# A change to a kernel

A Trainium2 kernel in raw Bass. Each change is traced through the code before it is run; then its result is given, and at the end why.

## The inputs

From the reference program:

~~~python
kernel_name = 'mk_adaln_d1_jaxref_r2_01b6d6'
~~~

The reference program's inputs, by name, type and shape:

~~~text
L0_attn_x: float32 [8, 1024, 512]
L0_attn_Wq: float32 [512, 512]
L0_attn_bq: float32 [512]
L0_attn_Wk: float32 [512, 512]
L0_attn_Wv: float32 [512, 512]
L0_attn_bv: float32 [512]
L0_attn_Wo: float32 [512, 512]
L0_attn_bo: float32 [512]
L0_attn_lna_w: float32 [512]
L0_attn_lnc_w: float32 [32]
L0_attn_lnd_w: float32 [32]
L0_attn_Wlq: float32 [32, 32]
L0_attn_blq: float32 [32]
L0_attn_Wlk: float32 [32, 32]
L0_attn_blk: float32 [32]
L0_attn_Wlv: float32 [32, 32]
L0_attn_blv: float32 [32]
L0_attn_temp: float32 []
L0_attn_threshold: float32 []
L0_attn_factor: float32 []
L0_ffn_weight: float32 [512, 512]
L0_ffn_bias: float32 [512]
L0_c: float32 [8, 512]
L0_wmod: float32 [512, 3072]
~~~

## The kernel

This version passes the check below. Parts that the changes do not touch are left out, as marked.

~~~python
from contextlib import ExitStack
import concourse.bass as bass
from concourse import mybir
F32 = mybir.dt.float32
F32R = mybir.dt.float32r
BF16 = mybir.dt.bfloat16
FP8 = mybir.dt.float8e4
ALU = mybir.AluOpType
ACT = mybir.ActivationFunctionType
AX = mybir.AxisListType.X
B, T, D = 8, 1024, 512
HEADS, HD, E, ITERS = 16, 32, 16, 3
P = 128
NC = D // P
TILES = 4
GROUPS = B * T // (P * TILES)
QB = 32
NB = D // QB
# ... lines 19 to 26 stand in the diff
def fold_slot(b, k):
    return 56 + k if b == B else 8 * b - 5 + k
FOLDS = {fold_slot(b, k): (b, k) for b in range(1, B + 1) for k in range(NC)}
def build(nc, x, xh, WqT, WkT, WvT, WoT, bo, lna, BDs, rows, columns, masks, w, cT, wmod, ident, out):
    mod_dram = nc.dram_tensor("mod_scratch", (ROWS, B, D), F32, kind="Internal").ap()
    xg = x.rearrange("b (g p j) d -> (b g) p j d", p=P, j=TILES)
    og = out.rearrange("b (g p j) d -> (b g) p j d", p=P, j=TILES)
    with ExitStack() as ctx:
        def sb(name, shape, dt=F32):
            return ctx.enter_context(nc.sbuf_tensor(name, shape, dt))
        def sem(name):
            return ctx.enter_context(nc.semaphore(name))
        X1 = sb("X1", [P, XSLOTS, TILES, D])
        U = sb("U", [P, 2, TILES, D])
        DD = sb("DD", [P, TILES, D])
        Q8 = sb("Q8", [P, 2, HALF, D], FP8)
# ... lines 43 to 47 left out
        Wd = sb("Wd", [P, NC, D])
        G = sb("G", [P, D], F32R)
# ... lines 50 to 59 stand in the diff
        ss = sb("ss", [P, TILES])
        sd = sb("sd", [P, 2, TILES])
        eps = sb("eps", [P, 1])
# ... lines 63 to 65 left out
        amax = sb("amax", [P, 2, HALF * NB])
        idf = sb("idf", [P, P])
        Wb = sb("Wb", [P, NC, D])
        msp = sb("msp", [P, 5, D])
        row_bc = sb("row_bc", [P, D])
        xs = sb("xs", [P, D])
        hs = sb("hs", [P, D])
# ... lines 73 to 76 left out
        LNC, LND, BLK, BLV, BQ, BV, TEMP, THR, FAC, GM, BO, BIAS = 0, 1, 2, 3, 4, 8, 12, 13, 14, 16, 20, 24
        aux = sb("aux", [P, 8])
# ... lines 79 to 84 left out
        early, late = (sb(n, [P, 4, D]) for n in ("early", "late"))
# ... lines 86 to 95 left out
        odd, att = (sb(n, [P, D]) for n in ("odd", "att"))
# ... lines 97 to 100 left out
        MODS = (2, 5, 4, 3, 1, 0)
# ... lines 102 to 108 stand in the diff
        Wplain = [Wd[:, n, :] for n in range(NC)]
        gate_sign = sb("gate_sign", [P, NC * B])
        cTs = sb("cTs", [P, NC, B])
        cE = sb("cE", [P, NC, B])
        ps = ctx.enter_context(nc.psum_tensor("ps", [P, 8, D], F32))
        XT_BANK, Y_BANK, W_BANK = 0, 2, 4
        ba, bb = ps[:, 6, :], ps[:, 7, :]
        own = ps[:, 5, :]
        s64 = own[:, 0:64].rearrange("p (h n) -> p h n", h=2)
        inv = own[:, 64:128].rearrange("p (h n) -> p h n", h=2)
        rsp, lmax, ksum, qrs = own[:, 128:128 + TILES], own[:, 144:160], own[:, 160:176], own[:, 176:192]
        def by_column(a):
            return a.rearrange("p (n b) -> p n b", b=B)
        sign, size = by_column(gate_sign[:]), by_column(own[:, 352:384])
# ... lines 123 to 172 stand in the diff
        @block.sync
        def _(sp):
            def mod_row(buf, b, which, signal):
# ... lines 176 to 184 stand in the diff
                sp.dma_start(X1[:, g % XSLOTS, :, :], xg[g]).then_inc(x_in[g % XSLOTS], 16)
            def store(g, j0, j1):
                sp.wait_ge(o_done, TILES * g + j1)
# ... lines 188 to 194 stand in the diff
            load_x(1)
# ... lines 196 to 234 stand in the diff
                    mod_row(sb_bc[:, b % 2, :], b, SB, sb_in[b % 2])
                if 1 <= t and t + 5 < GROUPS:
                    load_x(t + 5)
                if t == 11:
                    sp.wait_ge(lg_mm, 4 * ITERS)
# ... lines 240 to 249 stand in the diff
                if i != g % XSLOTS:
                    sp.wait_ge(stored[i], 16 * len(range(i, GROUPS, XSLOTS)))
# ... lines 252 to 256 left out
            sp.wait_ge(stored[g % XSLOTS], 16 * (len(range(g % XSLOTS, GROUPS, XSLOTS)) + 2))
            sp.wait_ge(head_stored, 16 * B)
# ... lines 259 to 281 stand in the diff
                    pool.wait_ge(c_rows, 1)
                else:
                    pool.wait_ge(c_in[b % 2], 16 * ((b + 1) // 2))
# ... lines 285 to 296 left out
            def scale_weights(b, dst, c0=0, c1=NC):
# ... lines 298 to 303 left out
                    pool.wait_ge(wt_mm, NC * b)
# ... lines 305 to 323 stand in the diff
            act.dma_start(col[:], columns).then_inc(vec_in, 16)
# ... lines 325 to 328 left out
            def chunked(bank):
                return bank.rearrange("p (c r) -> p c r", c=NC)
# ... lines 331 to 343 left out
            def normalise(g, h):
                if h == 0:
                    act.wait_ge(nm_done, g + 1)
# ... lines 347 to 361 stand in the diff
                    A.activation(unused[:, j % 2, :], X1[:, g % XSLOTS, j, :], ACT.Identity,
                                 accum_out=total[:, j:j + 1]).then_inc(sum_done, 1)
            def deviations(g, h):
                if h == 0:
                    act.wait_ge(sum_done, TILES * g + TILES)
                    A.activation(negm[:, g % 2, :], total[:], ACT.Identity, scale=-1.0 / D).then_inc(mean_done, 1)
                    act.wait_ge(mean_done, g + 1)
                for j in range(HALF * h, HALF * (h + 1)):
                    if h == 1:
                        act.wait_ge(ss_done, TILES * g + j - 1)
                    A.activation(unused[:, j % 2, :], X1[:, g % XSLOTS, j, :], ACT.Square, bias=negm[:, g % 2, j:j + 1],
                                 accum_out=ss[:, j:j + 1]).then_inc(ss_done, 1)
                if h == 1:
                    act.wait_ge(ss_done, TILES * g + TILES)
                    A.activation(sd[:, g % 2, :], ss[:], ACT.Sqrt, scale=1.0 / D, bias=eps[:]).then_inc(sd_done, 1)
# ... lines 377 to 402 left out
            def head_work(q):
# ... lines 404 to 408 left out
                elif q == 3:
# ... lines 410 to 416 stand in the diff
                    for c in range(NC):
                        a = A.activation(vT[:, c, :], ba[:, c * P:(c + 1) * P], ACT.Identity,
                                         bias=col[:, BV + c:BV + c + 1])
# ... lines 420 to 423 left out
                elif q == AFTER + 2:
                    act.wait_ge(attT_mm, 1)
                    A.copy(attT, chunked(ba)).then_inc(attT_cp, 1)
                elif q == AFTER + 5:
                    norm_std(2)
# ... lines 429 to 455 stand in the diff
            for q in range(LAST):
# ... lines 457 to 460 left out
                if q == 0:
                    deviations(1, 1)
# ... lines 463 to 502 stand in the diff
                m.then_inc(signal, 1)
            def weight_turn(b, k, bank):
# ... lines 505 to 509 left out
                for c in range(NC):
# ... lines 511 to 542 stand in the diff
            def product(n):
                b = n // (2 * TILES)
                bank = ps[:, Y_BANK + n % 2, :]
# ... lines 546 to 556 stand in the diff
                pe.wait_ge(xh_done, n + 1)
# ... lines 558 to 582 left out
            def attend(i, o):
                if o == 0:
                    pe.wait_ge(q_ready, i + 1)
                    pe.wait_ge(kT_ready, i + 1)
# ... lines 587 to 593 stand in the diff
                        pe.wait_ge(dn_step, 1)
# ... lines 595 to 642 left out
            def head_work(q):
                i, o = pass_of(q)
                if i is not None:
                    attend(i, o)
# ... lines 647 to 652 stand in the diff
                elif q == 4:
# ... lines 654 to 675 left out
                elif q == AFTER + 10:
                    pe.wait_ge(sxl_done, 1)
                    pe.wait_ge(wt_low, NC * (B + 1))
                    for k in range(NC):
                        M(bb, SH[:, k, :], WH[:, 0, k, :], start=k == 0, stop=False)
# ... lines 681 to 693 stand in the diff
                    transposes(q + 1)
# ... lines 695 to 704 left out
        def _(dve):
            W_ = nc.vector
            TT, TS, STT, RED, REC = (W_.tensor_tensor, W_.tensor_scalar, W_.scalar_tensor_tensor,
                                     W_.tensor_reduce, W_.reciprocal)
            chain = [0]
            def link(ins):
                ins.then_inc(dve_step, 1)
                chain[0] += 1
                dve.wait_ge(dve_step, chain[0])
            def blocks(a):
                return a.rearrange("p j (n k) -> p (j n) k", k=QB)
# ... lines 716 to 718 left out
            link(TS(cE[:], cE[:], 1.0, None, ALU.add))
# ... lines 720 to 726 stand in the diff
            def quantise_scales(src, nblk):
                top, scale, inverse = (own[:, n:n + nblk] for n in (192, 224, 256))
                link(RED(top, blocks(src), AX, ALU.max, apply_absolute_value=True))
                link(TS(scale, top, 64.0 / 7.5, 64e-30, ALU.mult, ALU.max))
                link(REC(inverse, scale))
            def quantise_values(src, q8, nblk):
                scale, inverse = (own[:, n:n + nblk] for n in (224, 256))
                blk, q = blocks(src), blocks(q8)
                link(TT(q, blk, wide(inverse), ALU.mult, saturate=False))
                return TT(blk, q, wide(scale), ALU.mult)
            def temperatures():
# ... lines 738 to 745 left out
                TT(t1, t0, no, ALU.add).then_inc(t_ok, 1)
                dve.wait_ge(t_sqrt, 1)
                link(REC(rs, rs))
# ... lines 749 to 755 stand in the diff
                link(TT(size, size, sign, ALU.mult))
                W_.tensor_copy(TA[:, :, dst, :], size).then_inc(dve_step, 1)
# ... lines 758 to 763 stand in the diff
                               cE[:].unsqueeze(3).to_broadcast([P, NC, B, E])).then_inc(c_heads, 1)
                dve.wait_ge(vec_in, 32)
                temperatures()
                for i in range(2):
                    link(RED(lsm[:, i:i + 1], lrow[:, i, 0:HD], AX, ALU.add))
                    link(TS(lsm[:, i:i + 1], lsm[:, i:i + 1], 1.0 / HD, None, ALU.mult))
                    TS(lrow[:, i, :], lrow[:, i, :], lsm[:, i:i + 1], None, ALU.subtract).then_inc(rows_ok, 1)
# ... lines 771 to 777 stand in the diff
                    hi, lo = (LR[n:n + 1, r, :].rearrange("p (c f) -> p c f", c=NC) for n in (0, 32))
                    W_.tensor_copy(hi, row).then_inc(lrow_done, 1)
                    dve.wait_ge(lrow_done, 2 * r + 1)
                    TT(lo, row, hi.bitcast(F32), ALU.subtract).then_inc(lrow_done, 1)
            def centre_diagonals():
# ... lines 783 to 789 left out
                W_.memset(dn[:, 4:5], 0.0).then_inc(bd_done, 1)
            def first_modulate():
# ... lines 792 to 810 stand in the diff
                return a.unsqueeze(2).to_broadcast([P, HEADS, HD])
            def chunked(bank):
                return bank.rearrange("p (c r) -> p c r", c=NC)
# ... lines 814 to 883 left out
            def head_work(q):
# ... lines 885 to 887 left out
                if q == 0:
# ... lines 889 to 903 stand in the diff
                elif q == 4:
# ... lines 905 to 909 left out
                elif q == 8:
                    dve.wait_ge(q_mm, 1)
                    STT(qT, chunked(bb), float(HD) ** -0.25,
                        col[:, BQ:BQ + 4].unsqueeze(2).to_broadcast([P, NC, P]),
# ... lines 914 to 938 stand in the diff
                    dve.wait_ge(y_done, n - 1)
# ... lines 940 to 948 left out
            def scales(g):
                dve.wait_ge(sd_done, g + 1)
                REC(rsp, sd[:, g % 2, :]).then_inc(rs_done, 1)
                REC(rstd[:, g % 2, :], sd[:, g % 2, :]).then_inc(rs_done, 1)
                dve.wait_ge(rs_done, 2 * g + 2)
                TT(nmr[:, g % 2, :], negm[:, g % 2, :], rsp, ALU.mult).then_inc(nm_done, 1)
            def maxima(g, h):
                if g == 0 and h == 0:
                    dve.wait_ge(h_first, 1)
                else:
# ... lines 959 to 970 stand in the diff
                if g > 0:
                    dve.wait_ge(xt_done, TILES * (g - 1) + HALF * (h + 1))
                dve.wait_ge(q_done, 2 * g + h + 1)
                TT(blocks(DD[:, HALF * h:HALF * (h + 1), :]), blocks(Q8[:, h]), wide(s64[:, h, :]),
                   ALU.mult).then_inc(xd_done, 1)
            def add_tile(n):
                g, j = divmod(n, TILES)
                dve.wait_ge(y_done, n + 1)
# ... lines 979 to 1001 stand in the diff
            for k in range(NC):
# ... lines 1003 to 1008 stand in the diff
                if q >= 1:
# ... lines 1010 to 1031 stand in the diff
def kernel(L0_attn_x, L0_attn_Wq, L0_attn_bq, L0_attn_Wk, L0_attn_Wv, L0_attn_bv, L0_attn_Wo, L0_attn_bo,
# ... lines 1033 to 1043 left out
    odd = (r // E) % 2
# ... lines 1045 to 1072 left out
~~~

## The check

Each version is built for the chip and then run in the instruction-level simulator with its race detector on. The run must end, and the outputs must be finite and agree with the reference within bounds. A version can fail by a data race, a semaphore race, a deadlock, NaN or inf, wrong values, a read of memory that it has not written, or a refusal by the build. The simulator fills memory that was never written with NaN and refuses most reads of bytes that still belong to an earlier tile. The race detector takes semaphore waits and drains, with what follows from them, as order. Queue order serves between TensorE's matmuls and transposes, except in the row-tile case below; on another engine it does not order a compute instruction's write after an earlier compute instruction's read, whatever the distance. It also counts as data races, when nothing orders them, two engines on one PSUM bank and 32-partition quadrant, reads included; two matmuls from different row tiles of one tiling mode into one bank and quadrant; and two Pool instructions in which different Q7 cores both read or both write the same 16 partitions, the cores being counted from each operand's start partition. A wait on an engine's compute instruction covers its earlier compute instructions. Most reads of SBUF or PSUM bytes last written under another tensor's name are refused, padding included.

## Change 1, to the kernel above

~~~diff
--- before.py
+++ after.py
@@ -19,8 +19,8 @@
 EPS = 1e-5
 HALF = 2
 XSLOTS = 6
-V, C, SB, GB, GBIAS, GA = range(6)
-ROWS = 6
+GBIAS, V, GB, GA, C, SB = range(6)
+COLUMNS, ROWS = 4, 6
 LAST = TILES * GROUPS
 BEGIN, PERIOD = 9, 15
 AFTER = BEGIN + 2 * PERIOD + 12
@@ -50,10 +50,11 @@
         pick = sb("pick", [P, B], F32R)
         onesr = sb("onesr", [P, P], F32R)
         LR = sb("LR", [P, 2, D], F32R)
-        v_bc = sb("v_bc", [P, 2, D])
+        v_bc = sb("v_bc", [P, D])
         c_bc = sb("c_bc", [P, 2, D])
         sb_bc = sb("sb_bc", [P, 2, D])
-        TA = sb("TA", [P, NC, ROWS, B])
+        TA = sb("TA", [P, NC, COLUMNS, B])
+        s32 = sb("s32", [P, 2, NB * HALF])
         bn = sb("bn", [P, 6])
         total = sb("total", [P, TILES])
         negm = sb("negm", [P, 2, TILES])
@@ -102,7 +103,10 @@
         Wv, Wk, Wo = early, late, early
         mod_w = (X1[:, 3, :, :], X1[:, 4, :, :], X1[:, 5, :, :], U[:, 1, :, :], early[:], late[:])
         cH = hs[:].rearrange("p (k r) -> p k r", k=NC)
-        mod_rows = msp[0:ROWS * B, 2, :]
+        gate_rows = [msp[0:B, n, :] for n in (0, 1)]
+        column_rows = msp[0:COLUMNS * B, 2, :]
+        sb_rows, c_rows_all = msp[0:B, 3, :], msp[0:B, 0, :]
+        bo_bc, gate_tmp = att[:], odd[:]
         Wfirst = [Wb[:, n, :] for n in range(NC)]
         Wsecond = [odd[:], att[:], sq[:, 0, :], sq[:, 1, :]]
         Wscaled = Wfirst
@@ -123,50 +127,64 @@
         def mods(i):
             return by_column(bb[:, 32 * i:32 * i + 32])
         blq_out = bb[:, 200:201]
-        V_BANK, V0_BANK, V1_BANK, C_BANK, S_BANK, GBIAS_BANK = 0, 6, 4, 2, 3, 6
+        V_BANK, GATE_ROWS, COLUMN_ROWS, C_BANK, S_BANK, LATE_ROWS = 0, 6, 1, 2, 3, 7
         CA_BANK, SA_BANK = 6, 4
         W_FIRST_BANKS = (4, 0, 1, 6)
         x_in = [sem(f"x_in{i}") for i in range(XSLOTS)]
         stored = [sem(f"stored{i}") for i in range(XSLOTS)]
-        v_in = [sem(f"v_in{i}") for i in range(2)]
+        x_added = [sem(f"x_added{i}") for i in range(XSLOTS)]
         c_in = [sem(f"c_in{i}") for i in range(2)]
         sb_in = [sem(f"sb_in{i}") for i in range(2)]
-        wmod_in = [sem(f"wmod_in{i}") for i in range(6)]
+        wmod_in = [sem(f"wmod_in{i}") for i in range(7)]
         (x1_done, sum_done, mean_done, ss_done, sd_done, rs_done, nm_done, z_done, u_done, h_done, am_done,
          s_done, iv_done, q_done, xd_done, xt_done, xh_done, xl_done, y_done, o_done) = (sem(n) for n in (
              "x1_done", "sum_done", "mean_done", "ss_done", "sd_done", "rs_done", "nm_done", "z_done",
              "u_done", "h_done", "am_done", "s_done", "iv_done", "q_done", "xd_done", "xt_done",
              "xh_done", "xl_done", "y_done", "o_done"))
         (c_loaded, small_in, w_in, vec_in, mk_in, bd_in, xs_in, lna_in, bo_in, wq_in, wk_in, wv_in, wo_in,
-         scratch_out, msp2_in, head_stored, cleared, zeroed, dve_step) = (sem(n) for n in (
+         msp2_in, head_stored, cleared, dve_step) = (sem(n) for n in (
              "c_loaded", "small_in", "w_in", "vec_in", "mk_in", "bd_in", "xs_in", "lna_in", "bo_in", "wq_in", "wk_in",
-             "wv_in", "wo_in", "scratch_out", "msp2_in", "head_stored", "cleared", "zeroed", "dve_step"))
-        (v_col, gb_col, c_col, s_col, c_heads, v_mm, c_mm, s_mm, gbias_mm, rows_mm, v_rows, c_rows,
-         s_rows, rows_cp, picked, g_rows, x1_first, u_first, h_first) = (sem(n) for n in (
-             "v_col", "gb_col", "c_col", "s_col", "c_heads", "v_spread", "c_spread", "s_spread", "gbias_mm",
-             "rows_mm", "v_rows", "c_rows", "s_rows", "rows_cp", "picked", "g_rows",
-             "x1_first", "u_first", "h_first"))
+             "wv_in", "wo_in", "msp2_in", "head_stored", "cleared", "dve_step"))
+        (ga_mm, c_mm, s_mm, rows_mm, rows_cp, gate_mm, v_row, c_rows, s_rows, gb_col, rows_turned, columns_cp,
+         columns_out, sb_out, c_out, g_rows, u_first, h_first, c_heads, xd1_done, s32_done) = (
+            sem(n) for n in (
+                "ga_mm", "c_mm", "s_mm", "rows_mm", "rows_cp", "gate_mm", "v_row", "c_rows", "s_rows", "gb_col",
+                "rows_turned", "columns_cp", "columns_out", "sb_out", "c_out", "g_rows", "u_first",
+                "h_first", "c_heads", "xd1_done", "s32_done"))
         bd_done, hs_sa = sem("bd_done"), sem("hs_sa")
         (exp_c, silu_done, mod_mm, wd_done, wscaled, wt_mm,
          wt_high, wt_low, var_done, std_done, hs_done, hT_mm, hT_cp, q_mm, k_mm, vv_mm, q_ready, kT_ready,
          vT_ready, rows_ok, blq_mm, blq_cp, lrow_done, t_ok, t_sqrt, qc_mm, kc_mm, vn_mm, kv_mm, qc_cp, kc_sq, vn_cp, vq_mm,
          lvar_done, lstd_done, kn_done, knT_mm, knT_cp, lg_mm, sub_done, ex_done, eT_done, pv_mm,
-         ai_done, aiT_mm, dsum_done, dsum_mm, stop_done, attT_mm, attT_cp, proj_mm, sxd_done, sxT_mm,
+         ai_done, aiT_mm, dsum_done, dsum_mm, attT_mm, attT_cp, proj_mm, sxd_done, sxT_mm,
          sxh_cp, sxl_done, sy_mm, head_out) = (sem(n) for n in (
              "exp_c", "silu_done", "mod_mm", "wd_done", "wscaled", "wt_mm", "wt_high", "wt_low", "var_done", "std_done", "hs_done", "hT_mm",
              "hT_cp", "q_mm", "k_mm", "v_mm", "q_ready", "kT_ready", "vT_ready", "rows_ok", "blq_mm", "blq_cp", "lrow_done",
              "t_ok", "t_sqrt", "qc_mm", "kc_mm", "vn_mm", "kv_mm", "qc_cp", "kc_sq", "vn_cp", "vq_mm",
              "lvar_done", "lstd_done", "kn_done", "knT_mm", "knT_cp", "lg_mm", "sub_done", "ex_done",
-             "eT_done", "pv_mm", "ai_done", "aiT_mm", "dsum_done", "dsum_mm", "stop_done", "attT_mm",
+             "eT_done", "pv_mm", "ai_done", "aiT_mm", "dsum_done", "dsum_mm", "attT_mm",
              "attT_cp", "proj_mm", "sxd_done", "sxT_mm", "sxh_cp", "sxl_done", "sy_mm", "head_out"))
         (ksum_done, lrs_done, lg_done, lmax_done, esum_done, einv_done, diff_done, keep_done, att_done,
-         prev_done, dn_step) = (sem(n) for n in (
+         dn_step) = (sem(n) for n in (
              "ksum_done", "lrs_done", "lg_done", "lmax_done", "esum_done", "einv_done", "diff_done",
-             "keep_done", "att_done", "prev_done", "dn_step"))
+             "keep_done", "att_done", "dn_step"))
         block = ctx.enter_context(nc.Block())
         def due(q, lead):
             g, r = divmod(q + lead, TILES)
             return g if r == 0 and 0 <= g < GROUPS else None
+        def additions(g):
+            return g // XSLOTS + (g % XSLOTS >= 2)
+        NORMAL = {2: (3, 3), 3: (6, 6), 4: (8, 9)}
+        DEVIATE = {2: (2, 2), 3: (5, 5), 4: (7, 7)}
+        SUM = {2: (1, 1), 3: (4, 4), 4: (5, 6)}
+        def halves(q, early, lead):
+            done = [(g, h) for g, slots in early.items() for h in range(2) if slots[h] == q]
+            for h in range(2):
+                g = due(q, lead - h)
+                if g is not None and g > 4:
+                    done.append((g, h))
+            return done
+        FILLING = 3
         def pass_of(q):
             i, o = divmod(q - BEGIN, PERIOD)
             return (i, o) if 0 <= i < ITERS else (None, None)
@@ -176,9 +194,10 @@
                 sp.dma_start(buf, mod_dram[which, b:b + 1, :].to_broadcast([P, D])).then_inc(signal, 16)
             def chunked(a):
                 return a.rearrange("(k p) n -> p k n", p=P)
-            def load_mod(i):
+            def load_mod(i, k0=0, k1=NC):
                 n = MODS[i]
-                sp.dma_start(mod_w[i], chunked(wmod[:, n * D:(n + 1) * D])).then_inc(wmod_in[i], 16)
+                sp.dma_start(mod_w[i][:, k0:k1, :], chunked(wmod[k0 * P:k1 * P, n * D:(n + 1) * D])
+                             ).then_inc(wmod_in[i if k1 == NC else 6], 16)
             def load_x(g):
                 if g >= XSLOTS:
                     sp.wait_ge(stored[g % XSLOTS], 16 * (g // XSLOTS))
@@ -188,7 +207,9 @@
                 sp.dma_start(og[g, :, j0:j1, :], X1[:, g % XSLOTS, j0:j1, :]).then_inc(stored[g % XSLOTS], 16)
             sp.dma_start(cTs[:], cT.rearrange("(k p) b -> p k b", p=P)).then_inc(c_loaded, 16)
             sp.dma_start(idf[:], ident).then_inc(small_in, 16)
-            load_mod(0)
+            load_mod(0, 0, HALF)
+            load_mod(0, HALF, NC)
+            sp.dma_start(bo_bc, bo[None, :].to_broadcast([P, D])).then_inc(bo_in, 16)
             load_x(0)
             sp.dma_start(Wd[:], w.rearrange("(c p) k -> p c k", p=P)).then_inc(w_in, 16)
             load_mod(1)
@@ -196,39 +217,35 @@
             load_mod(2)
             load_mod(3)
             load_x(2)
+            sp.wait_ge(columns_cp, 1)
+            sp.dma_start(mod_dram[0:COLUMNS].rearrange("w b d -> (w b) d"), column_rows).then_inc(columns_out, 16)
             load_mod(4)
             load_mod(5)
+            load_x(3)
             sp.dma_start(xs[:], xh).then_inc(xs_in, 16)
             sp.dma_start(row_bc[:], lna[None, :].to_broadcast([P, D])).then_inc(lna_in, 16)
             sp.dma_start(BD[:], BDs).then_inc(bd_in, 16)
-            sp.wait_ge(mod_mm, 1)
-            load_x(3)
-            sp.wait_ge(rows_cp, 1)
-            sp.dma_start(mod_dram.rearrange("w b d -> (w b) d"), mod_rows).then_inc(scratch_out, 16)
-            sp.wait_ge(scratch_out, 16)
-            mod_row(c_bc[:, 1, :], 1, C, c_in[1])
-            mod_row(sb_bc[:, 1, :], 1, SB, sb_in[1])
+            load_x(4)
+            sp.wait_ge(rows_cp, 3)
+            sp.dma_start(mod_dram[SB], sb_rows).then_inc(sb_out, 16)
             sp.wait_ge(wt_mm, NC)
             sp.dma_start(Wb[:], chunked(WqT)).then_inc(wq_in, 16)
-            sp.wait_ge(mod_mm, 5)
+            sp.wait_ge(rows_cp, 4)
+            sp.dma_start(mod_dram[C], c_rows_all).then_inc(c_out, 16)
+            sp.wait_ge(sb_out, 16)
+            mod_row(sb_bc[:, 1, :], 1, SB, sb_in[1])
+            sp.wait_ge(c_out, 16)
+            mod_row(c_bc[:, 1, :], 1, C, c_in[1])
+            sp.wait_ge(mod_mm, 1)
             sp.dma_start(Wv[:], chunked(WvT)).then_inc(wv_in, 16)
-            sp.wait_ge(mod_mm, 6)
+            sp.wait_ge(mod_mm, 2)
             sp.dma_start(Wk[:], chunked(WkT)).then_inc(wk_in, 16)
-            load_x(4)
             load_x(5)
             for t in range(GROUPS):
                 if t >= 1:
                     store(t - 1, 0, TILES)
-                if t % 2 == 1 and t + 5 < GROUPS:
-                    b = (t + 5) // 2
-                    if b >= 2:
-                        sp.wait_ge(x1_done, 2 * 2 * (b - 1))
-                        mod_row(v_bc[:, b % 2, :], b, V, v_in[b % 2])
                 if t % 2 == 0 and t + 4 < GROUPS:
                     b = (t + 4) // 2
-                    if b == 2:
-                        sp.wait_ge(x1_done, 2 * 2)
-                        mod_row(v_bc[:, b % 2, :], b, V, v_in[b % 2])
                     sp.wait_ge(u_done, 2 * 2 * (b - 1))
                     mod_row(c_bc[:, b % 2, :], b, C, c_in[b % 2])
                     sp.wait_ge(h_done, 2 * 2 * (b - 1))
@@ -240,10 +257,10 @@
                     sp.dma_start(Wo[:], chunked(WoT)).then_inc(wo_in, 16)
                     sp.dma_start(row_bc[:], bo[None, :].to_broadcast([P, D])).then_inc(bo_in, 16)
                     for b in range(B):
-                        sp.dma_start(msp[E * b:E * b + E, 0:1, :], mod_dram[GA:GA + 1, b, :].unsqueeze(0).to_broadcast([E, 1, D])
-                                     ).then_inc(msp2_in, 16)
-                        sp.dma_start(msp[E * b:E * b + E, 1:5, :], mod_dram[C:GBIAS + 1, b, :].unsqueeze(0).to_broadcast([E, 4, D])
-                                     ).then_inc(msp2_in, 16)
+                        for w0, w1 in ((GBIAS, V), (GB, ROWS)):
+                            sp.dma_start(msp[E * b:E * b + E, max(w0 - 1, 0):w1 - 1 if w0 else 1, :],
+                                         mod_dram[w0:w1, b, :].unsqueeze(0).to_broadcast([E, w1 - w0, D])
+                                         ).then_inc(msp2_in, 16)
             g = GROUPS - 1
             store(g, 0, 2)
             for i in range(XSLOTS):
@@ -259,23 +276,33 @@
         @block.gpsimd
         def _(pool):
             nc.gpsimd.memset(G[:].bitcast(F32), 0.0).then_inc(cleared, 1)
-            nc.gpsimd.memset(eps[:], EPS).then_inc(zeroed, 1)
+            nc.gpsimd.memset(eps[:], EPS).then_inc(cleared, 1)
             nc.gpsimd.memset(ones[:], 1.0).then_inc(cleared, 1)
             nc.gpsimd.memset(onesr[:].bitcast(F32), 1.0).then_inc(cleared, 1)
             nc.gpsimd.memset(LR[:].bitcast(F32), 0.0).then_inc(cleared, 1)
             def spread(a):
                 return a.unsqueeze(1).to_broadcast([P, HALF, D])
             def add_attn_bias(g):
-                b = g // 2
-                if b < 2:
-                    pool.wait_ge(v_rows, b + 1)
-                else:
-                    pool.wait_ge(v_in[b % 2], 16 * (b // 2))
+                pool.wait_ge(v_row, 1)
+                pool.wait_ge(x_in[g], 16)
+                for h in range(2):
+                    a = X1[:, g, HALF * h:HALF * (h + 1), :]
+                    nc.gpsimd.tensor_tensor(a, a, spread(v_bc[:]), ALU.add).then_inc(x1_done, 1)
+            def sum_by_dma(g):
+                if g == 2:
+                    pool.wait_ge(columns_out, 16)
                 pool.wait_ge(x_in[g % XSLOTS], 16 * (g // XSLOTS + 1))
-                for h in range(g == 0, 2):
-                    a = X1[:, g % XSLOTS, HALF * h:HALF * (h + 1), :]
-                    nc.gpsimd.tensor_tensor(a, a, spread(v_bc[:, b % 2, :]), ALU.add
-                                            ).then_inc(x1_done, 2 if g == 0 else 1)
+                nc.gpsimd.dma_start(X1[:, g % XSLOTS, :, :],
+                                    mod_dram[V, g // 2:g // 2 + 1, :].unsqueeze(1).to_broadcast([P, TILES, D]),
+                                    accum_op=ALU.add).then_inc(x_added[g % XSLOTS], 16)
+            def blocks(a):
+                return a.rearrange("p j (n k) -> p (j n) k", k=QB)
+            def from_grid(g):
+                pool.wait_ge(xt_done, TILES * g)
+                pool.wait_ge(q_done, 2 * g + 2)
+                nc.gpsimd.tensor_tensor(blocks(DD[:, HALF:TILES, :]), blocks(Q8[:, 1]),
+                                        s32[:, g % 2, :].unsqueeze(2).to_broadcast([P, HALF * NB, QB]),
+                                        ALU.mult).then_inc(xd1_done, 1)
             def modulate(g):
                 b = g // 2
                 if b == 0:
@@ -305,19 +332,22 @@
                 for c in range(c0, c1):
                     nc.gpsimd.tensor_scalar(dst[c], Wd[:, c, :], TA[:, c, GB, b:b + 1], 1.0,
                                             ALU.mult, ALU.mult).then_inc(wscaled, 1)
-            add_attn_bias(0)
             add_attn_bias(1)
             scale_weights(0, Wfirst, 0, HALF)
             scale_weights(0, Wfirst, HALF, NC)
             modulate(0)
-            add_attn_bias(2)
+            sum_by_dma(2)
             scale_weights(1, Wsecond)
+            sum_by_dma(3)
             for g in range(1, GROUPS):
                 modulate(g)
+                if g - 1 > FILLING:
+                    from_grid(g - 1)
                 if g % 2 == 1 and 3 <= g < GROUPS - 1:
                     scale_weights((g + 1) // 2, Wscaled)
-                if g + 2 < GROUPS:
-                    add_attn_bias(g + 2)
+                if g + 3 < GROUPS:
+                    sum_by_dma(g + 3)
+            from_grid(GROUPS - 1)
         @block.scalar
         def _(act):
             A = nc.scalar
@@ -347,15 +377,17 @@
                     if g >= 2:
                         act.wait_ge(q_done, 2 * (g - 1))
                     if g == 1:
-                        act.wait_ge(mod_mm, 4)
+                        act.wait_ge(rows_mm, 3)
                 for j in range(HALF * h, HALF * (h + 1)):
                     A.activation(U[:, g % 2, j, :], X1[:, g % XSLOTS, j, :], ACT.Identity,
                                  bias=nmr[:, g % 2, j:j + 1], scale=rstd[:, g % 2, j:j + 1]).then_inc(z_done, 1)
             def sums(g, h):
-                if g == 0 and h == 0:
-                    act.wait_ge(x1_first, 1)
+                if g == 0:
+                    act.wait_ge(v_row, h + 2)
+                elif g == 1:
+                    act.wait_ge(x1_done, h + 1)
                 else:
-                    act.wait_ge(x1_done, 2 * g + h + 1)
+                    act.wait_ge(x_added[g % XSLOTS], 16 * additions(g))
                 for j in range(HALF * h, HALF * (h + 1)):
                     if h == 1:
                         act.wait_ge(sum_done, TILES * g + j - 1)
@@ -410,7 +442,6 @@
                     norm_std(1)
                 elif q == 5:
                     act.wait_ge(hT_mm, 1)
-                    act.wait_ge(scratch_out, 16)
                     A.copy(hT, chunked(ba)).then_inc(hT_cp, 1)
                 elif q == 7:
                     act.wait_ge(vv_mm, 1)
@@ -429,27 +460,30 @@
                 elif q == AFTER + 8:
                     act.wait_ge(sxT_mm, 1)
                     A.activation(SH[:], chunked(ba), ACT.Identity).then_inc(sxh_cp, 1)
-            def spread_row(dst, bank, mm, signal, n):
-                act.wait_ge(mm, n)
-                A.copy(dst, ps[:, bank, :]).then_inc(signal, 1)
+            def copy_rows(dst, bank, n, bias=0.0):
+                act.wait_ge(rows_mm, n)
+                A.activation(dst, ps[0:B, bank, :], ACT.Identity, bias=bias).then_inc(rows_cp, 1)
             act.wait_ge(t_ok, 1)
             A.activation(tsc[:, 4, :], tsc[:, 3, :], ACT.Sqrt).then_inc(t_sqrt, 1)
-            act.wait_ge(zeroed, 1)
-            spread_row(v_bc[:, 0, :], V0_BANK, v_mm, v_rows, 2)
+            act.wait_ge(cleared, 2)
+            copy_rows(gate_rows[0], GATE_ROWS, 1)
             sums(0, 0)
-            spread_row(v_bc[:, 1, :], V1_BANK, v_mm, v_rows, 3)
             sums(0, 1)
-            for h in range(2):
-                deviations(0, h)
+            deviations(0, 0)
+            copy_rows(gate_rows[1], GATE_ROWS, 2)
+            deviations(0, 1)
+            act.wait_ge(rows_turned, 1)
+            A.copy(column_rows, ps[0:COLUMNS * B, COLUMN_ROWS, :]).then_inc(columns_cp, 1)
             normalise(0, 0)
-            spread_row(c_bc[:, 0, :], C_BANK, c_mm, c_rows, 1)
+            act.wait_ge(c_mm, 1)
+            A.activation(c_bc[:, 0, :], ps[:, C_BANK, :], ACT.Identity, bias=1.0).then_inc(c_rows, 1)
             normalise(0, 1)
-            spread_row(sb_bc[:, 0, :], S_BANK, s_mm, s_rows, 1)
+            act.wait_ge(s_mm, 1)
+            A.copy(sb_bc[:, 0, :], ps[:, S_BANK, :]).then_inc(s_rows, 1)
             sums(1, 0)
             for k in range(NC):
                 weight_high(0, k, W_FIRST_BANKS[k])
-            act.wait_ge(rows_mm, 1)
-            A.copy(mod_rows, ps[0:ROWS * B, S_BANK, :]).then_inc(rows_cp, 1)
+            copy_rows(sb_rows, LATE_ROWS, 3)
             sums(1, 1)
             high_part(0)
             deviations(1, 0)
@@ -463,40 +497,38 @@
                     for h in range(2):
                         normalise(1, h)
                 head_work(q)
-                for h in range(2):
-                    if (g := due(q, 6 - h)) is not None and g > 2 or q == 3 and (g := 2):
-                        normalise(g, h)
-                for h in range(2):
-                    if (g := due(q, 9 - h)) is not None and g > 2 or q == 1 and (g := 2):
-                        sums(g, h)
-                for h in range(2):
-                    if (g := due(q, 8 - h)) is not None and g > 2 or q == 2 and (g := 2):
-                        deviations(g, h)
+                if q == 1:
+                    copy_rows(c_rows_all, LATE_ROWS, 4, 1.0)
+                for g, h in halves(q, NORMAL, 9):
+                    normalise(g, h)
+                for g, h in halves(q, DEVIATE, 11):
+                    deviations(g, h)
+                for g, h in halves(q, SUM, 13):
+                    sums(g, h)
         @block.tensor
         def _(pe):
             M, TR = nc.tensor.matmul, nc.tensor.transpose
-            def modulation(i):
+            def spread(i, bank, signal):
+                for k in range(NC):
+                    pe.wait_ge(wmod_in[6 if i == 0 and k < HALF else i], 16)
+                    m = M(ps[:, bank, :], cE[:, k, 0:1].to_broadcast([P, P]), mod_w[i][:, k, :],
+                          start=k == 0, stop=k == NC - 1)
+                m.then_inc(signal, 1)
+            def rows_of(i, bank):
                 pe.wait_ge(wmod_in[i], 16)
+                for k in range(NC):
+                    m = M(ps[0:B, bank, :], cE[:, k, :], mod_w[i][:, k, :], start=k == 0, stop=k == NC - 1)
+                m.then_inc(rows_mm, 1)
+            def gate_columns(i):
+                pe.wait_ge(rows_cp, i + 1)
                 for n in range(NC):
-                    for k in range(NC):
-                        m = M(mods(i)[:, n, :], mod_w[i][:, k, n * P:(n + 1) * P], cE[:, k, :],
-                              start=k == 0, stop=k == NC - 1)
-                m.then_inc(mod_mm, 1)
-            def spread(bank, which, b, signal):
-                for n in range(NC):
-                    m = M(ps[:, bank, n * P:(n + 1) * P], TA[:, n, which, b:b + 1].to_broadcast([P, P]), idf[:],
-                          start=True, stop=True)
-                m.then_inc(signal, 1)
+                    m = TR(mods(i)[:, n, :], gate_rows[i][:, n * P:(n + 1) * P], idf[0:B, 0:B])
+                m.then_inc(gate_mm, 1)
             def head_rows(i, bank):
                 pe.wait_ge(wmod_in[i], 16)
                 for k in range(NC):
                     m = M(ps[:, bank, :], cH[:, k, :], mod_w[i][:, k, :], start=k == 0, stop=k == NC - 1)
                 m.then_inc(mod_mm, 1)
-            def rows_of(bank, w0, w1, signal):
-                for n in range(NC):
-                    m = TR(ps[0:(w1 - w0) * B, bank, n * P:(n + 1) * P],
-                           TA[:, n, w0:w1, :].rearrange("p w b -> p (w b)"), idf[:])
-                m.then_inc(signal, 1)
             def turn(dst, src, signal):
                 for k in range(NC):
                     m = TR(dst[:, k * P:(k + 1) * P], src[:, k * P:(k + 1) * P], idf[:])
@@ -511,32 +543,36 @@
                     m = TR(ps[:, bank, c * P:(c + 1) * P], src[c][:, k * P:(k + 1) * P], idf[:])
                 m.then_inc(wt_mm, 1)
             pe.wait_ge(silu_done, 1)
-            modulation(0)
+            spread(0, V_BANK, ga_mm)
+            rows_of(0, GATE_ROWS)
             pe.wait_ge(small_in, 16)
-            pe.wait_ge(v_col, 1)
-            spread(V_BANK, V, 0, v_mm)
-            spread(V0_BANK, V, 0, v_mm)
-            spread(V1_BANK, V, 1, v_mm)
-            pe.wait_ge(cleared, 2)
+            gate_columns(0)
+            pe.wait_ge(cleared, 3)
             pe.wait_ge(rows_ok, 2)
             M(blq_out, lrow[0:1, 0, :], ones[0:1, 0:1], start=True, stop=True).then_inc(blq_mm, 1)
-            modulation(1)
+            rows_of(1, GATE_ROWS)
+            gate_columns(1)
+            spread(2, C_BANK, c_mm)
             pe.wait_ge(gb_col, 1)
-            pe.wait_ge(v_rows, 1)
-            rows_of(GBIAS_BANK, GBIAS, GBIAS + 1, gbias_mm)
-            modulation(2)
-            pe.wait_ge(c_col, 1)
-            spread(C_BANK, C, 0, c_mm)
-            modulation(3)
-            pe.wait_ge(s_col, 1)
-            spread(S_BANK, SB, 0, s_mm)
+            for n in range(NC):
+                m = TR(ps[0:COLUMNS * B, COLUMN_ROWS, n * P:(n + 1) * P],
+                       TA[:, n, :, :].rearrange("p w b -> p (w b)"), idf[:])
+            m.then_inc(rows_turned, 1)
+            spread(3, S_BANK, s_mm)
+            pe.wait_ge(blq_cp, 1)
+            rows_of(3, LATE_ROWS)
             def transposes(n):
                 g, j = divmod(n, TILES)
                 if n >= 2:
                     pe.wait_ge(xl_done, n - 1)
                 else:
                     pe.wait_ge(wt_low, 2 + n)
-                pe.wait_ge(xd_done, 2 * g + j // HALF + 1)
+                if g <= FILLING:
+                    pe.wait_ge(xd_done, 2 * g + j // HALF + 1)
+                elif j < HALF:
+                    pe.wait_ge(xd_done, g + FILLING + 2)
+                else:
+                    pe.wait_ge(xd1_done, g - FILLING)
                 for c in range(NC):
                     m = TR(ps[:, XT_BANK + n % 2, c * P:(c + 1) * P], DD[:, j, c * P:(c + 1) * P], idf[:])
                 m.then_inc(xt_done, 1)
@@ -546,11 +582,10 @@
                 if n % (2 * TILES) == 0:
                     pe.wait_ge(wt_low, NC * (b + 1))
                 if n == 0:
-                    pe.wait_ge(picked, 1)
-                    pe.wait_ge(g_rows, 2)
                     pe.wait_ge(u_first, 1)
+                    pe.wait_ge(g_rows, 3)
                 if n == 1:
-                    pe.wait_ge(rows_cp, 1)
+                    pe.wait_ge(h_first, 1)
                 if n >= 2:
                     pe.wait_ge(o_done, n - 1)
                 M(bank, pick[:, b:b + 1].to_broadcast([P, P]), G[:], start=True, stop=False)
@@ -587,7 +622,7 @@
                     M(ba, BD[:, 0, :], qT, start=True, stop=True).then_inc(qc_mm, 1)
                     if i == 0:
                         pe.wait_ge(lrow_done, 4)
-                        pe.wait_ge(cleared, 4)
+                        pe.wait_ge(cleared, 5)
                         pe.wait_ge(bd_done, 1)
                         pe.wait_ge(mk_in, 16)
                     if i == 2:
@@ -647,6 +682,8 @@
                 if q == 0:
                     pe.wait_ge(c_heads, 1)
                     pe.wait_ge(wt_low, NC)
+                    pe.wait_ge(rows_cp, 3)
+                    rows_of(2, LATE_ROWS)
                     head_rows(4, CA_BANK)
                 elif q == 1:
                     head_rows(5, SA_BANK)
@@ -681,13 +718,11 @@
                         M(bb, SH[:, k, :], WL[:, 0, k, :], start=False, stop=False)
                         m = M(bb, SL[:, k, :], WH[:, 0, k, :], start=False, stop=k == NC - 1)
                     m.then_inc(sy_mm, 1)
-            pe.wait_ge(v_rows, 2)
+            pe.wait_ge(v_row, 1)
+            pe.wait_ge(columns_cp, 1)
+            pe.wait_ge(g_rows, 3)
             for k in range(NC):
-                if k == 3:
-                    pe.wait_ge(g_rows, 2)
                 weight_turn(0, k, W_FIRST_BANKS[k])
-            pe.wait_ge(h_first, 1)
-            rows_of(S_BANK, 0, ROWS, rows_mm)
             transposes(0)
             for q in range(LAST):
                 if q + 1 < LAST:
@@ -720,7 +755,7 @@
             link(REC(cE[:], cE[:]))
             TT(cE[:], cE[:], cTs[:], ALU.mult).then_inc(silu_done, 1)
             dve.wait_ge(small_in, 16)
-            TT(pick[:], idf[:, 0:B], idf[:, 32:32 + B], ALU.add).then_inc(picked, 1)
+            TT(pick[:], idf[:, 0:B], idf[:, 32:32 + B], ALU.add).then_inc(g_rows, 1)
             def quantise(src, q8, nblk):
                 quantise_scales(src, nblk)
                 return quantise_values(src, q8, nblk)
@@ -749,7 +784,7 @@
                 link(TT(rs, rs, ok, ALU.mult))
                 link(TT(rs, rs, no, ALU.add))
             def gate(i, dst, vec, res, signal):
-                dve.wait_ge(mod_mm, i + 1)
+                dve.wait_ge(gate_mm, i + 1)
                 link(TS(sign, mods(i), 0.0, 0.5, ALU.is_ge, ALU.subtract))
                 link(STT(size, sign, 2.0, mods(i), ALU.mult, ALU.mult))
                 link(TS(size, size, 0.25, 2.0, ALU.max, ALU.mult))
@@ -758,6 +793,26 @@
                 chain[0] += 1
                 TT(TA[:, :, res, :], size, col[:, vec:vec + NC].unsqueeze(2).to_broadcast([P, NC, B]),
                    ALU.mult).then_inc(signal, 1)
+            def first_v():
+                m = ps[:, V_BANK, :]
+                dve.wait_ge(ga_mm, 1)
+                link(TS(gate_tmp, m, 0.0, 0.5, ALU.is_ge, ALU.subtract))
+                link(STT(m, gate_tmp, 2.0, m, ALU.mult, ALU.mult))
+                dve.wait_ge(bo_in, 16)
+                link(STT(m, m, 0.25, bo_bc, ALU.max, ALU.mult))
+                STT(v_bc[:], gate_tmp, 2.0, m, ALU.mult, ALU.mult).then_inc(v_row, 1)
+                dve.wait_ge(v_row, 1)
+                dve.wait_ge(x_in[0], 16)
+                for h in range(2):
+                    a = X1[:, 0, HALF * h:HALF * (h + 1), :]
+                    TT(a, a, v_bc[:].unsqueeze(1).to_broadcast([P, HALF, D]), ALU.add).then_inc(v_row, 1)
+            def gate_bias_rows():
+                dve.wait_ge(cleared, 1)
+                dve.wait_ge(columns_cp, 1)
+                row = ps[0:B, COLUMN_ROWS, :]
+                W_.tensor_copy(G[0:B, :], row).then_inc(g_rows, 1)
+                dve.wait_ge(g_rows, 2)
+                TT(G[32:32 + B, :], row, G[0:B, :].bitcast(F32), ALU.subtract).then_inc(g_rows, 1)
             def early_constants():
                 dve.wait_ge(silu_done, 1)
                 W_.tensor_copy(cH.rearrange("p k (b e) -> p k b e", b=B),
@@ -771,7 +826,7 @@
                 link(TS(aux[:, 1:2], col[:, LNC:LNC + 1], col[:, LND:LND + 1], float(HD) ** -0.5, ALU.mult, ALU.mult))
                 link(TS(col[:, BQ:BQ + 4], col[:, BQ:BQ + 4], float(HD) ** -0.25, None, ALU.mult))
             def bias_rows():
-                dve.wait_ge(cleared, 4)
+                dve.wait_ge(cleared, 5)
                 dve.wait_ge(rows_ok, 2)
                 for r in range(2):
                     row = lrow[0:1, r + 1, :].unsqueeze(1).to_broadcast([1, NC, P])
@@ -792,19 +847,12 @@
                 a = U[:, 0, 0:HALF, :]
                 dve.wait_ge(z_done, HALF)
                 dve.wait_ge(c_rows, 1)
-                TT(a, a, spread(C_BANK), ALU.mult).then_inc(u_first, 1)
+                STT(a, spread(C_BANK), 1.0, a, ALU.add, ALU.mult).then_inc(u_first, 1)
                 dve.wait_ge(u_first, 1)
                 dve.wait_ge(s_rows, 1)
                 TT(a, a, spread(S_BANK), ALU.add).then_inc(h_first, 1)
             def spread(bank):
                 return ps[:, bank, :].unsqueeze(1).to_broadcast([P, HALF, D])
-            def gate_bias_rows():
-                dve.wait_ge(cleared, 1)
-                dve.wait_ge(gbias_mm, 1)
-                row = ps[0:B, GBIAS_BANK, :]
-                W_.tensor_copy(G[0:B, :], row).then_inc(g_rows, 1)
-                dve.wait_ge(g_rows, 1)
-                TT(G[32:32 + B, :], row, G[0:B, :].bitcast(F32), ALU.subtract).then_inc(g_rows, 1)
             def heads(a):
                 return a.rearrange("p (h d) -> p h d", d=HD)
             def wide16(a):
@@ -889,15 +937,14 @@
                     dve.wait_ge(xs_in, 16)
                     moments(xs[:], 0)
                 elif q == 1:
-                    dve.wait_ge(blq_mm, 1)
-                    W_.tensor_copy(aux[:, 0:1], blq_out).then_inc(blq_cp, 1)
                     bias_rows()
                 elif q == 2:
-                    dve.wait_ge(blq_cp, 1)
+                    dve.wait_ge(rows_cp, 4)
+                    dve.wait_ge(c_out, 16)
                     normal(msp[:, 0, :], xs[:], 0)
-                    dve.wait_ge(mod_mm, 5)
+                    dve.wait_ge(mod_mm, 1)
                     link(STT(msp[:, 0, :], ps[:, CA_BANK, :], 1.0, msp[:, 0, :], ALU.add, ALU.mult))
-                    dve.wait_ge(mod_mm, 6)
+                    dve.wait_ge(mod_mm, 2)
                     TT(bb, ps[:, SA_BANK, :], msp[:, 0, :], ALU.add).then_inc(hs_sa, 1)
                     dve.wait_ge(hs_sa, 1)
                     moments(bb, 1)
@@ -914,25 +961,25 @@
                         ALU.mult, ALU.add).then_inc(q_ready, 1)
                 elif q == AFTER + 4:
                     dve.wait_ge(proj_mm, 1)
-                    dve.wait_ge(bo_in, 16)
+                    dve.wait_ge(bo_in, 32)
                     dve.wait_ge(msp2_in, 2 * 16 * B)
                     link(TT(bb, bb, row_bc[:], ALU.add))
-                    link(TT(bb, bb, msp[:, 0, :], ALU.mult))
+                    link(TT(bb, bb, msp[:, 2, :], ALU.mult))
                     link(TT(xs[:], xs[:], bb, ALU.add))
                     moments(xs[:], 2)
                 elif q == AFTER + 5:
                     normal(bb, xs[:], 2)
-                    link(TT(bb, bb, msp[:, 1, :], ALU.mult))
-                    link(TT(hs[:], bb, msp[:, 2, :], ALU.add))
+                    link(TT(bb, bb, msp[:, 3, :], ALU.mult))
+                    link(TT(hs[:], bb, msp[:, 4, :], ALU.add))
                 elif q == AFTER + 6:
                     quantise(hs[:].unsqueeze(1), Qh[:].unsqueeze(1), NB).then_inc(sxd_done, 1)
-                    link(TT(xs[:], xs[:], msp[:, 4, :], ALU.add))
+                    link(TT(xs[:], xs[:], msp[:, 0, :], ALU.add))
                 elif q == AFTER + 8:
                     dve.wait_ge(sxh_cp, 1)
                     TT(SL[:], chunked(ba), SH[:].bitcast(F32), ALU.subtract).then_inc(sxl_done, 1)
                 elif q == AFTER + 11:
                     dve.wait_ge(sy_mm, 1)
-                    link(TT(bb, bb, msp[:, 3, :], ALU.mult))
+                    link(TT(bb, bb, msp[:, 1, :], ALU.mult))
                     TT(xs[:], xs[:], bb, ALU.add).then_inc(head_out, 1)
             def low_part(n):
                 if n >= 2:
@@ -959,12 +1006,21 @@
                     dve.wait_ge(h_done, 2 * g + h + 1)
                 RED(amax[:, h, :], blocks(U[:, g % 2, HALF * h:HALF * (h + 1), :]), AX, ALU.max,
                     apply_absolute_value=True).then_inc(am_done, 1)
-                dve.wait_ge(am_done, 2 * g + h + 1)
-                TS(s64[:, h, :], amax[:, h, :], 64.0 / 7.5, 64e-30, ALU.mult, ALU.max).then_inc(s_done, 1)
-                dve.wait_ge(s_done, 2 * g + h + 1)
-                REC(inv[:, h, :], s64[:, h, :]).then_inc(iv_done, 1)
+            def block_scales(g, h0, h1):
+                dve.wait_ge(am_done, 2 * g + h1)
+                TS(s64[:, h0:h1, :], amax[:, h0:h1, :], 64.0 / 7.5, 64e-30, ALU.mult, ALU.max).then_inc(s_done, h1 - h0)
+                dve.wait_ge(s_done, 2 * g + h1)
+                REC(inv[:, h0:h1, :], s64[:, h0:h1, :]).then_inc(iv_done, h1 - h0)
+                if g > FILLING:
+                    if g - 2 > FILLING:
+                        dve.wait_ge(xd1_done, g - 2 - FILLING)
+                    W_.tensor_copy(s32[:, g % 2, :], s64[:, 1, :]).then_inc(s32_done, 1)
             def to_grid(g, h):
                 dve.wait_ge(iv_done, 2 * g + h + 1)
+                if h == 1 and g > FILLING:
+                    dve.wait_ge(s32_done, g - FILLING)
+                    if g - 1 > FILLING:
+                        dve.wait_ge(xd1_done, g - 1 - FILLING)
                 TT(blocks(Q8[:, h]), blocks(U[:, g % 2, HALF * h:HALF * (h + 1), :]), wide(inv[:, h, :]),
                    ALU.mult, saturate=False).then_inc(q_done, 1)
             def from_grid(g, h):
@@ -979,23 +1035,20 @@
                 a = X1[:, g % XSLOTS, j, :]
                 TT(a, ps[:, Y_BANK + n % 2, :], a, ALU.add).then_inc(o_done, 1)
             early_constants()
-            gate(0, GA, BO, V, v_col)
-            dve.wait_ge(v_mm, 1)
-            dve.wait_ge(x_in[0], 16)
-            TT(X1[:, 0, 0:HALF, :], X1[:, 0, 0:HALF, :], spread(V_BANK), ALU.add).then_inc(x1_first, 1)
+            first_v()
             dve.wait_ge(w_in, 16)
             quantise(Wd[:, 0:HALF, :], Q8[:, 0], HALF * NB).then_inc(wd_done, 1)
+            gate(0, GA, BO, V, dve_step)
+            chain[0] += 1
+            dve.wait_ge(blq_mm, 1)
+            W_.tensor_copy(aux[:, 0:1], blq_out).then_inc(blq_cp, 1)
             gate(1, GB, BIAS, GBIAS, gb_col)
-            quantise_scales(Wd[:, HALF:NC, :], HALF * NB)
             scales(0)
-            quantise_values(Wd[:, HALF:NC, :], Q8[:, 1], HALF * NB).then_inc(wd_done, 1)
-            dve.wait_ge(mod_mm, 3)
-            TS(TA[:, :, C, :], mods(2), 1.0, None, ALU.add).then_inc(c_col, 1)
+            quantise(Wd[:, HALF:NC, :], Q8[:, 1], HALF * NB).then_inc(wd_done, 1)
             gate_bias_rows()
-            dve.wait_ge(mod_mm, 4)
-            W_.tensor_copy(TA[:, :, SB, :], mods(3)).then_inc(s_col, 1)
             first_modulate()
             maxima(0, 0)
+            block_scales(0, 0, 1)
             dve.wait_ge(wd_done, 2)
             to_grid(0, 0)
             from_grid(0, 0)
@@ -1003,6 +1056,7 @@
                 weight_low(0, k, W_FIRST_BANKS[k])
             low_part(0)
             maxima(0, 1)
+            block_scales(0, 1, 2)
             to_grid(0, 1)
             from_grid(0, 1)
             for q in range(LAST):
@@ -1010,22 +1064,33 @@
                     add_tile(q - 1)
                 if q == 0:
                     scales(1)
-                if q == 3:
-                    scales(2)
                 if q + 1 < LAST:
                     low_part(q + 1)
                 if q - 1 in FOLDS:
                     weight_low(*FOLDS[q - 1], W_BANK)
-                if (g := due(q, 6)) is not None and g > 2:
-                    scales(g)
-                if (g := due(q, 1)) is not None:
+                for g, h in halves(q, NORMAL, 9):
+                    if h == 0:
+                        scales(g)
+                if (g := due(q, 1)) is not None and g <= FILLING:
                     to_grid(g, 1)
                     from_grid(g, 1)
-                if (g := due(q, 2)) is not None:
+                if (g := due(q, 2)) is not None and g <= FILLING:
                     from_grid(g, 0)
                     maxima(g, 1)
-                if (g := due(q, 3)) is not None:
+                    block_scales(g, 1, 2)
+                if (g := due(q, 3)) is not None and g <= FILLING:
                     maxima(g, 0)
+                    block_scales(g, 0, 1)
+                    to_grid(g, 0)
+                if (g := due(q, 3)) is not None and g > FILLING:
+                    from_grid(g, 0)
+                    to_grid(g, 1)
+                if (g := due(q, 6)) is not None and g > FILLING:
+                    maxima(g, 0)
+                if (g := due(q, 5)) is not None and g > FILLING:
+                    maxima(g, 1)
+                if (g := due(q, 4)) is not None and g > FILLING:
+                    block_scales(g, 0, 2)
                     to_grid(g, 0)
                 head_work(q)
             add_tile(LAST - 1)
~~~

### Trace

1. Hunks in the diff's order.
- Constants: row order GBIAS=0, V=1, GB=2, GA=3, C=4, SB=5; COLUMNS=4.
- Buffers: `v_bc` loses a slot, `TA` drops to 4 rows, `s32` is new. `gate_rows`, `column_rows`, `sb_rows` and `c_rows_all` lie in `msp`; `bo_bc` is `att`, `gate_tmp` is `odd`.
- Banks: V_BANK 0, GATE_ROWS 6, COLUMN_ROWS 1, LATE_ROWS 7. `mods` and `blq_out` stay in `bb`, bank 7.
- Semaphores: `x_added`, `wmod_in[6]`, `gate_mm`, `v_row`, `columns_cp`, `xd1_done`, `s32_done` and others; `v_col`, `v_rows`, `c_col`, `s_col`, `scratch_out` are gone.
- SP: new stores to `mod_dram`, new load order, new `msp` layout.
- Pool: `sum_by_dma` accumulates into X1; `from_grid` fills half of DD.
- ACT: `copy_rows`, new `sums` waits, new schedule.
- PE: `spread`, `rows_of`, `gate_columns`; setup loses its wait on `v_col`.
- DVE: `first_v`, `gate` on `gate_mm`, `gate_bias_rows`, `block_scales`, new schedule.

2. TA and the row numbers. `gate(0, GA, BO, V, dve_step)` writes rows 3 and 1; `gate(1, GB, BIAS, GBIAS, gb_col)` writes rows 2 and 0. PE turns all four only after `pe.wait_ge(gb_col, 1)`, which covers the earlier DVE writes. The turned rows number 4*8 = 32, and GBIAS sits in partitions 0 to 7, which `gate_bias_rows` reads as `ps[0:B, COLUMN_ROWS, :]` after `columns_cp`. The extra increment on `dve_step` is matched by `chain[0] += 1`. `g_rows` goes 1 (pick), 2 (copy), 3 (subtract), so the waits on 2 and 3 match.

3. Head rows in `msp`. The pair (0,1) fills slot 0; (2,6) fills slots 1 to 5 exclusive, so 1=GB, 2=GA, 3=C, 4=SB. The head then multiplies by slot 2 for GA, 3 for C (with the 1.0 added by `copy_rows`), adds 4 for SB, and uses 0 and 1 at the end. The values line up.

4. X1 reused after the mod weights. Slot 3 holds mod 0, slot 4 mod 1, slot 5 mod 2. `load_x(3)` and `load_x(4)` follow `sp.wait_ge(columns_cp, 1)`, reached only after `rows_turned`, which PE issues after `spread(0...)`, `rows_of(0...)` and `rows_of(1...)`. `load_x(5)` follows `mod_mm` 2, after `rows_of(2, LATE_ROWS)`. U slot 1 holds mod 3 until `rows_mm` 3, which is `rows_of(3...)`, and `normalise(1,0)` waits for exactly that. Closed.

5. The accumulating DMA. It reads and later writes its destination, and the Trainium skill's DMA page says only a full completion count orders that. `sum_by_dma(g)` waits for `x_in` in full, and `sums` waits for `x_added` at 16*additions(g): g=2 gives 16, g=6 (slot 0) 16, g=8 (slot 2) 32, g=15 (slot 3) 48. Groups 3, 9 and 15 make three additions in slot 3, so 48 is right. The source row comes after `columns_out` 16.

6. Steady state, g=4: `xd_done` stands at 8 after four groups of two, and PE asks for 4+3+2 = 9, the first DVE half of group 4. The other half asks for `xd1_done` 1, from Pool's `from_grid(4)`. That waits for `xt_done` 16, reached by transposes(15) at q=14, and is issued after `modulate(5)`, which does not depend on group 4's transposes. `to_grid(g,1)` waits for the previous Pool read of Q8. For g=15 the trailing `from_grid(GROUPS - 1)` supplies the last half. No cycle appears in these lines.

7. Setup order for a deadlock. SP stops at `columns_cp` after issuing mods 0 to 3. PE needs `rows_cp` 1 and 2 from ACT; ACT needs `v_row` 2 and 3 from `first_v`, which needs `ga_mm`, `bo_in` and `x_in[0]`, all issued before. `gate(1)` needs `gate_mm` 2 and gives `gb_col`; ACT then gets `rows_turned`. The chain ends.

8. Bank 7 in the setup. `gate_columns(0)` transposes into `mods(0)`, that is `bb[:, 0:32]` with `bb` = `ps[:, 7, :]`. DVE's `gate(0, ...)` begins `dve.wait_ge(gate_mm, i + 1)` and then reads `mods(i)` in `TS(sign, mods(i), ...)` and in `STT(size, sign, 2.0, mods(i), ...)`.
What does PE do after `gate_mm` 1? Its next lines are `pe.wait_ge(cleared, 3)`, `pe.wait_ge(rows_ok, 2)`, then `M(blq_out, lrow[0:1, 0, :], ones[0:1, 0:1], ...)`. `blq_out` is `bb[:, 200:201]`: the same bank, all four quadrants. Could one of those waits imply that DVE has read `mods(0)`? `cleared` is Pool's memsets. `rows_ok` reaches 2 inside `early_constants`, before `first_v` and before `gate(0)` on DVE. Neither does.
Is DVE held until the matmul ends? It waits for `blq_mm` only after `gate(0)`. So the matmul's write and DVE's two reads are unordered either way. Before the change, PE waited for `v_col`, given by the last instruction of `gate(0)`, ahead of this matmul; that wait is gone.

9. The same bank again. After the matmul come `rows_of(1, GATE_ROWS)` in bank 6 and `gate_columns(1)`, four transposes into `bb[:, 32:64]`. Their wait is `rows_cp` 2, from ACT's `copy_rows(gate_rows[1], ...)`, which follows `deviations(0, 0)` and `rows_mm` 2. ACT has waited for `v_row` 3, which comes from `first_v`, still before `gate(0)`. So these writes are also unordered with `gate(0)`'s reads. DVE's read of `blq_out` is likewise open against `gate_columns(1)`: PE waits for `blq_cp` only later, before `rows_of(3, LATE_ROWS)`.
Disjoint columns do not help: the Trainium skill's PSUM page says a TensorE write and a VectorE access in one bank and quadrant collide even at different addresses.

10. Other banks. Bank 6: `rows_of(1)` follows `gate_columns(0)`, which waited for ACT's copy through `rows_cp` 1. Bank 0: `first_v` reads it, and weight turns wait for `v_row` and `g_rows` 3. Bank 2: DVE's read follows `c_rows`, after ACT's read. Bank 3 has the same shape through `s_rows`. Bank 1: DVE follows `columns_cp`. These are ordered.

11. Weighing. The layout, counts and steady pipeline hold. The fault met first is bank 7 in the setup: the `blq_out` matmul against `gate(0)`'s reads of `mods(0)`, followed by `gate_columns(1)` against the same reads and against the copy of `blq_out`. No printed wait orders them, and the setup lines of both engines and the whole of `gate` are in view. A detector that goes by semaphore order should report a PSUM bank conflict, though the values would probably come out right.

Verdict before the run: it fails with a data race (chance of passing: 8 in 100).

### Result

The version failed with a data race.

~~~text
PsumBankConflict: PSUM bank conflict (core 0): DVE READ(ps) and the earlier PE WRITE(ps) both use PSUM bank 7, partitions 0-31, and nothing orders them: the earlier instruction is PE instruction #13 and engine DVE is only synchronized with PE instructions through #12.
Prior Instruction I-1275 :  PE Matmult wait:S[rows_ok]>=2 out=[dt.float32@ps_set+3784:[[4096, 128], [1, 1]]] in=[dt.float32@ones_set:[[128, 1], [1, 1]], dt.float32@lrow_set:[[384, 1], [1, 128]]] start_tensor_calc=True stop_tensor_calc=True tile_size=(32, 128) tile_position=(0, 0)  update:S[blq_mm]++1
Current Instruction I-3625 : DVE TensorScalarPtr wait:S[gate_mm]>=1 out=[dt.float32@gate_sign_set:[[32, 128], [1, 32]]] in=[dt.float32@ps_set+3584:[[4096, 128], [1, 32]], 0, 0.5] op0=AluOpType.is_ge reverse0=False op1=AluOpType.subtract reverse1=False apply_transpose=False is_tensor_scalar_addr=False is_scalar_tensor_tensor=False is_tensor_tensor_scan=False negate_second_output=False  update:S[dve_step]++1
~~~

## Trying a fix

Steps 8 and 9: PE #13 is the `blq_out` matmul, I-3625 `gate(0)`'s first read after `gate_mm` 1. Moving the matmul ahead of `gate_columns(0)` lets `gate_mm` cover it; `gate_columns(1)` needs `blq_cp` 1, which covers both kinds of DVE read without a new semaphore.

~~~diff
--- before.py
+++ after.py
@@ -547,9 +547,10 @@
             rows_of(0, GATE_ROWS)
             pe.wait_ge(small_in, 16)
-            gate_columns(0)
             pe.wait_ge(cleared, 3)
             pe.wait_ge(rows_ok, 2)
             M(blq_out, lrow[0:1, 0, :], ones[0:1, 0:1], start=True, stop=True).then_inc(blq_mm, 1)
+            gate_columns(0)
             rows_of(1, GATE_ROWS)
+            pe.wait_ge(blq_cp, 1)
             gate_columns(1)
             spread(2, C_BANK, c_mm)
~~~

`gate_mm` 1 now follows the `blq_out` matmul, and `blq_cp` 1 follows both `gate(0)` and the copy, so bank 7 passes from PE to DVE and back in order. No count changes. The new wait closes no cycle: DVE reaches the copy with `ga_mm`, `bo_in`, `x_in[0]`, `w_in` and `gate_mm` 1, all supplied earlier. A second fault hidden in the new pipeline or in left-out lines remains the main risk. Chance of passing: 77 in 100.

The patched version passed the check.

The run confirms in the simulator that the new order is free of the race and of deadlock (not run on a chip). The patch cures the fault with real order. It gives up the overlap of `gate_columns(1)` with `gate(0)`, and leaves the later `blq_cp` wait before `rows_of(3, LATE_ROWS)` redundant. Another place: a signal from `gate(0)`'s last instruction, awaited before the unmoved matmul, with the `blq_cp` wait kept; that form was not run. The moved call and the added wait were not tested separately.

## Why change 1 failed

The rule is in the check's text and the Trainium skill's PSUM page: a TensorE write and a VectorE read in one bank and quadrant conflict when nothing orders them, at disjoint columns too. Before the change, `pe.wait_ge(v_col, 1)` protected the matmul. On trn2 an overlap raises `PSUM_COLLISION`, and colliding reads mostly return wrong data; a chip run would risk both (not run).

The trace in hindsight. The forecast was right, and step 8 decided it. Step 9's further conflicts, `gate_columns(1)` against `gate(0)`'s reads and against the copy of `blq_out`, were not reported by the run; in the patched version the wait for `blq_cp` 1 orders both. Step 6's claim that `modulate(5)` does not depend on group 4's transposes rests partly on left-out lines. Step 11's "the values would probably come out right" is a guess that the failing run does not settle. The pass of the patched version supports steps 2 to 7 in the simulator.

To carry over. When a change drops a semaphore wait, list every PSUM bank and 32-partition quadrant that the wait guarded, and check that each access there by one engine, read or write, is still ordered with the other engines' accesses, at any column.
